# A change to a kernel

A Trainium2 kernel in raw Bass. Each change is traced through the code before it is run; then its result is given, and at the end why.

## The inputs

The reference program's inputs, by name, type and shape:

~~~text
L0_attn_x: float32 [8, 1024, 128]
L0_attn_W_in: float32 [512, 128]
L0_attn_conv_w: float32 [256, 4]
L0_attn_conv_b: float32 [256]
L0_attn_W_x: float32 [96, 256]
L0_attn_W_dt: float32 [256, 64]
L0_attn_b_dt: float32 [256]
L0_attn_A_log: float32 [256, 16]
L0_attn_Dp: float32 [256]
L0_attn_W_out: float32 [128, 256]
L0_ffn_Wqkv: float32 [384, 128]
L0_ffn_bqkv: float32 [384]
L0_ffn_Wo: float32 [128, 128]
L0_ffn_bo: float32 [128]
L0_ffn_g1: float32 [128]
L0_ffn_be1: float32 [128]
L0_ffn_g2: float32 [128]
L0_ffn_be2: float32 [128]
L0_ffn_Wg: float32 [8, 128]
L0_ffn_W1: float32 [8, 128, 512]
L0_ffn_b1: float32 [8, 512]
L0_ffn_W2: float32 [8, 512, 128]
L0_ffn_b2: float32 [8, 128]
~~~

## The kernel

This version passes the check below. Parts that the changes do not touch are left out, as marked.

~~~python
from contextlib import ExitStack
import concourse.bass as bass
from concourse import mybir
ALU = mybir.AluOpType
ACT = mybir.ActivationFunctionType
AX = mybir.AxisListType
F32 = mybir.dt.float32
BF16 = mybir.dt.bfloat16
I32 = mybir.dt.int32
P = 128
SEQS, LENGTH, D = 8, 1024, 128
DI, NST, RANK, TAPS = 256, 16, 64, 4
HEADS, HD, EXPERTS, DF = 4, 32, 8, 512
EPS = 1e-5
LINEAR_FROM = 30.0
HALF = 512
STEPS = SEQS * LENGTH // HALF
CH = DI // P
TT = HALF // P
RING = 4
CM_RING = 8
GROUPS, GT = 16, 4
BLK = 32
BLKS = P // BLK
POS = BLK // SEQS
CAP = SEQS * LENGTH + P
# ... lines 27 to 29 left out
EARLY_FOLDS = EXPERTS
# ... lines 31 to 33 left out
def mamba(nc, sem, carrier, banks, pairs, sel, ident, half_neg, x, xt, w_in_t, conv_rows, per_channel, w_x_t, w_dt_t, w_out_t, x1, c_rows, rs, late_loads, s_late,
          biases, bias_parts, biases_in, bias_chain, w, arena, front, S, v_rows):
    ctx = ExitStack()
    def sb(name, shape, dt=F32):
        return ctx.enter_context(nc.sbuf_tensor(name, shape, dt))
    with ctx:
        ps_y, ps_bx = banks[0:2], banks[2:6]
        m1, m0 = banks[6:8]
# ... lines 42 to 56 left out
        eps = sb("eps", [P, TT])
# ... lines 58 to 60 left out
        rstd = sb("rstd", [P, TT, BLK])
        xnT = sb("xnT", [P, 2, TAPS - 1 + HALF])
        dbc = sb("dbc", [P, HALF])
        sp = front["xT"].rearrange("p (c l) -> p c l", c=CH)
        def both(first, second):
            return [first.rearrange("p (a b) -> p a b", a=second.shape[1]), second[:, :, :]]
        xc = both(front["qT"], sb("xc", [P, CH, HALF]))
        xd = sb("xd", [P, CH, HALF])
        zsT = sb("zsT", [P, 2, TT, DI])
        delta = both(front["xg"], sb("delta", [P, CH, HALF]))
        u = both(front["xn"], sb("u", [P, CH, HALF]))
        uT = both(front["vs"], sb("uT", [P, TT, DI]))
# ... lines 73 to 112 left out
        s_z = sem("z_ready")
# ... lines 114 to 573 left out
        def _(act):
# ... lines 575 to 588 left out
            def t_scale(t):
                act.wait_ge(s_trstd, 2 * t + 2)
                for j in range(TT):
                    i = act.activation(yg[:, 1, j * P:(j + 1) * P], m0[:, j * P:(j + 1) * P], ACT.Copy,
                                       scale=trstd[:, j:j + 1])
# ... lines 594 to 599 left out
            def f_xc(f):
# ... lines 601 to 603 left out
                for c in range(CH):
                    act.wait_ge(s_xc_mm, 2 * f + 1 + c)
                    act.activation(xc[parity(f)][:, c, :], bank_xc(f, c)[:, :], ACT.Silu,
                                   bias=cb[:, c:c + 1]).then_inc(s_xc, 1)
# ... lines 608 to 649 left out
            def decay(g, n):
# ... lines 651 to 655 left out
                for c in range(CH):
                    e = act.activation(abuf[:, n % RING, c, :], delta[parity(g)][:, c, :], ACT.Exp,
                                       scale=aneg[:, c, n:n + 1])
                e.then_inc(s_a, 1)
            def scaled(g, n):
# ... lines 661 to 665 left out
                for j in range(TT):
                    i = act.activation(ub[:, n // 2 % 2, j, :], uT[parity(g)][:, j, :], ACT.Copy,
                                       scale=bT[:, parity(g), j, n:n + 1])
# ... lines 669 to 682 left out
            def norm_ahead(j):
# ... lines 684 to 687 left out
                for i in range(TT):
                    c = (j * TT + i) * D
                    a = act.activation(front["xn"][:, c:c + D], front["xg"][:, c:c + D], ACT.Identity,
                                       bias=front["shift"][:, i:i + 1], scale=front["rstd"][:, i:i + 1])
                a.then_inc(S["b_normed"], 1)
            def copy_k(j):
                act.wait_ge(S["kz_cleared"], 16 * (j + 1))
                act.wait_ge(S["k_projected"], j + 1)
                kz = quarters[:, j, 0:TT * HEADS * P].rearrange("p (i h k) -> p i h k", i=TT, h=HEADS)
# ... lines 697 to 708 stand in the diff
                    norm_ahead(0)
                if n == 12:
                    norm_ahead(1)
                if n == 15:
                    act.wait_ge(S["b_transposed"], 2)
                    act.wait_ge(s_delta, STEPS)
                    act.activation(front["xT"][:, HALF:2 * HALF], m1[:, :], ACT.Copy).then_inc(S["xT_copied"], 1)
                if n == 6:
                    act.wait_ge(S["b_transposed"], 1)
                    act.wait_ge(s_delta, STEPS)
                    act.activation(front["xT"][:, 0:HALF], m1[:, :], ACT.Copy).then_inc(S["xT_copied"], 1)
                if n == 8:
# ... lines 721 to 727 stand in the diff
            def step(g):
# ... lines 729 to 788 left out
        def _(dve):
# ... lines 790 to 879 left out
            def gap_of_norm():
                dve.wait_ge(s_late, 16 * len(late_loads))
                dve.tensor_tensor(w["gap"][:, :], w["norm1"][:, 1:2], w["norm1"][:, 0:1], ALU.subtract).then_inc(S["gap_chain"], 1)
                dve.wait_ge(S["gap_chain"], 1)
                dve.tensor_scalar(w["gap"][:, :], w["gap"][:, :], 1.0 / D, None, ALU.mult).then_inc(S["gap_chain"], 1)
            def fold_w1(e):
                dve.wait_ge(S["weights_summed"], e + 1)
                dve.scalar_tensor_tensor(out=w["w1"][:, e, :], in0=w["w1"][:, e, :], scalar=w["norm1"][:, 0:1],
                                         in1=ps_bx[e % 4][:, :], op0=ALU.mult, op1=ALU.add).then_inc(S["w1_folded"], 1)
            def v_ahead():
# ... lines 890 to 899 stand in the diff
                if n == 4:
# ... lines 901 to 1030 left out
                pool.tensor_tensor(front["rstd"][:, :], front["vare"][:, :], half_neg[:, :], ALU.pow).then_inc(S["b_rstd"], 1)
                pool.wait_ge(S["b_rstd"], 2 * j + 1)
                pool.tensor_tensor(front["shift"][:, :], front["nmean"][:, :], front["rstd"][:, :], ALU.mult)\
# ... lines 1034 to 1101 left out
def attention(nc, sem, carrier, banks, pairs, sel, ident, half_neg, w, shared, x1, v_rows, routed, expert_loads, sb, arena, front, S):
    ps_s, ps_p, ps_to, ps_ot = banks[0:4]
    a1 = banks[4]
    a0, a2 = banks[6:8]
# ... lines 1106 to 1111 stand in the diff
    xg, xn = (front["xg"].rearrange("p (a i d) -> p a i d", a=2, i=GT),
              front["xn"].rearrange("p (a i d) -> p a i d", a=2, i=GT))
    stat, mv, rstd, shift = (front[n] for n in ("stat", "mv", "rstd", "shift"))
# ... lines 1115 to 1120 stand in the diff
    vbd = halves[:, 2:4, 0:GT * BLKS * P].rearrange("p a (i b d) -> p a i b d", i=GT, b=BLKS)
    xb = sb("xb", [P, DEEP, GT, D])
    mx = sb("mx", [P, GT * HEADS])
    sub = sb("sub", [P, GT * HEADS, BLK])
# ... lines 1125 to 1127 left out
    rs = sb("rs", [P, GT * HEADS])
    o = sb("o", [P, GT, D])
    oT = sb("oT", [P, GT, P])
    r1 = sb("r1", [P, 2, GT, D])
# ... lines 1132 to 1138 stand in the diff
    part_of_d = sb("one_over_d", [P, 1])
    consts_l = sb("logit_constants", [P, 2, EXPERTS])
    lx = sb("logits_of_x", [P, DEEP, GT, EXPERTS])
    lsum = sb("logits_unscaled", [P, 2, GT, EXPERTS])
# ... lines 1143 to 1171 left out
    after = sb("place_after_done", [P, 1])
# ... lines 1173 to 1178 left out
    def due(s, q):
        j = (s - q) // 4
# ... lines 1181 to 1186 stand in the diff
        return [j for j in due(s, q) if j >= made]
    def sync(sp):
# ... lines 1189 to 1194 stand in the diff
                sp.sem_inc(carrier, 1)
            sp.dma_start(xg[:, j % 2, :, :].rearrange("p i d -> p (i d)"), x1_g[j]).then_inc(S[f"xg_loaded{j % 2}"], 16)
        def load_pk(j):
            if j >= DEEP:
                sp.wait_ge(S[f"rows_scattered{j % DEEP}"], 16 * GT * (j // DEEP))
                sp.sem_inc(carrier, 1)
            if j == GROUPS // 2:
                sp.wait_ge(S["x1_stored"], 16 * STEPS)
                sp.sem_inc(carrier, 1)
            for i in range(GT):
                sp.dma_start(pk[:, j % DEEP, i, D:2 * D], x1_g[j][:, :, i * D:(i + 1) * D])\
                  .then_inc(S[f"pk_x1_loaded{j % DEEP}"], 16)
        def store_v(j):
            sp.wait_ge(S["v_copied"], j + 1)
            sp.sem_inc(carrier, 1)
            if j >= 2:
# ... lines 1211 to 1216 stand in the diff
            if j < 2:
                sp.wait_ge(S["cleared"], j + 1)
# ... lines 1219 to 1237 left out
        def slot(s):
            if s == -9:
                load_x(2)
# ... lines 1241 to 1246 stand in the diff
                load_v(0)
            for j in later(s, 1, 1):
                load_v(j)
            for j in due(s, 12):
# ... lines 1251 to 1255 left out
        return slot
# ... lines 1257 to 1262 stand in the diff
                mm = pe.transpose(a0[:, i * P:(i + 1) * P], xn[:, j % 2, i, :], ident[:, :])
            mm.then_inc(S["b_transposed"], 1)
        def project_qk(j):
            pe.wait_ge(S["xT_copied"], j + 1)
# ... lines 1267 to 1276 stand in the diff
            mm.then_inc(S["v_projected"], 1)
        def scores(j):
            if j == 0:
                pe.wait_ge(S["masks_made"], 2)
            else:
                pe.wait_ge(S["max_subtracted"], j)
# ... lines 1283 to 1289 stand in the diff
                    mm = pe.matmul(ps_s[c, i * P:(i + 1) * P], qT[:, j % 2, i * P + b * BLK:i * P + (b + 1) * BLK],
                                   kz[:, j % 2, i, :, c], start=False, stop=i == GT - 1)
            mm.then_inc(S["scores"], 1)
# ... lines 1293 to 1347 left out
        def fold_gate(part):
# ... lines 1349 to 1353 left out
            pe.wait_ge(S["gap_chain"], 4)
# ... lines 1355 to 1358 left out
            pe.matmul(a2[:, 3 * EXPERTS:4 * EXPERTS], w["norm1"][:, 1:2].broadcast_to([P, P]), w["wg"][:, :],
                      start=True, stop=True)
            for i in range(GT):
# ... lines 1362 to 1367 stand in the diff
                pe.matmul(a2[:, 2 * P:2 * P + EXPERTS], ones[:, :], cum_h[:, :], start=True, stop=True).then_inc(S["table_summed"], 1)
            elif part == 1:
                pe.wait_ge(S["early_chain"], 1)
                pe.matmul(a2[:, 2 * P:2 * P + EXPERTS], ones[:, :], more[:, :], start=True, stop=True)\
# ... lines 1372 to 1379 left out
        def late_table(part):
# ... lines 1381 to 1386 left out
            else:
                left = TILES - EARLY_TILES
                pe.wait_ge(S["table_chain"], TABLE_STEPS - 1)
                for i in range(2):
                    mm = pe.transpose(a2[0:1, i * P:i * P + left], cols[0:left, i:i + 1], ident[0:left, 0:left])
                mm.then_inc(S["table_summed"], 1)
# ... lines 1393 to 1398 stand in the diff
                sum_values(j)
            for j in due(s, 10):
# ... lines 1401 to 1419 left out
            if s == 83:
# ... lines 1421 to 1426 stand in the diff
            act.activation(out[:, :], out[:, :], ACT.Exp, scale=-0.5).then_inc(s_out, 1)
        def b_root(j):
# ... lines 1429 to 1434 stand in the diff
            if j >= 1:
# ... lines 1436 to 1438 left out
        def norm1(j):
            act.wait_ge(S["r1_rstd"], 3 * j + 3)
            if j >= DEEP:
                act.wait_ge(S[f"rows_scattered{j % DEEP}"], 16 * GT * (j // DEEP))
            for i in range(GT):
                a = act.activation(pk[:, j % DEEP, i, 0:D], r1[:, j % 2, i, :], ACT.Identity, bias=shift1[:, i:i + 1],
                                   scale=rstd1[:, i:i + 1])
            a.then_inc(S["r1_normed"], 1)
        def copy_xT(j):
            act.wait_ge(S["b_transposed"], j + 1)
            if j >= 1:
                act.wait_ge(S["v_projected"], j)
            act.activation(xT[:, :], a0[:, :], ACT.Copy).then_inc(S["xT_copied"], 1)
        def copy_q(j):
# ... lines 1453 to 1465 stand in the diff
                act.wait_ge(S["probs_transposed"], j - 1)
                act.wait_ge(S["summed"], j - 1)
            act.activation(pr[:, j % 2, :, :], sub[:, :, :].rearrange("p (i h) k -> p i (h k)", h=HEADS), ACT.Exp, scale=SCALE)\
# ... lines 1469 to 1475 left out
        def copy_oT(j):
            act.wait_ge(S["o_transposed"], j + 1)
            if j >= 1:
# ... lines 1479 to 1485 stand in the diff
                exponent(j)
            for j in later(s, -4, 2):
                copy_xT(j)
            for j in due(s, 8):
                copy_oT(j)
# ... lines 1491 to 1496 stand in the diff
                r1_root(j)
            for j in due(s, 15):
                norm1(j)
        return slot
    def vector(dve):
# ... lines 1502 to 1510 left out
        def less_mean(out, mean, root, s_out, before, s_used, j):
            dve.wait_ge(s_out, before + 2)
            dve.wait_ge(s_used, j)
# ... lines 1514 to 1519 stand in the diff
        def b_stats(j):
# ... lines 1521 to 1544 stand in the diff
            dve.tensor_reduce(mx[:, :], sc, AX.X, ALU.max).then_inc(S["max_found"], 1)
# ... lines 1546 to 1548 left out
            dve.tensor_tensor(sub[:, :, :], sc, mx[:, :].unsqueeze(2).broadcast_to([P, GT * HEADS, BLK]),
                              ALU.subtract).then_inc(S["max_subtracted"], 1)
# ... lines 1551 to 1564 left out
        def residual(j):
            dve.wait_ge(S["attn_projected"], j + 1)
# ... lines 1567 to 1584 stand in the diff
                dve.wait_ge(S["r1_rstd"], 3 * j)
            stats(lambda i: r1[:, j % 2, i, :], stat1, mv1, S["r1_stats"], j)
# ... lines 1587 to 1618 left out
        def fold_gate_columns():
            scale = w["norm1"][:, 0:1]
            dve.tensor_scalar(gate[:, :], w["wg"][:, :], scale, None, ALU.mult)
            dve.memset(eps1[:, :], EPS)
            dve.memset(part_of_d[:, :], 1.0 / D).then_inc(S["gap_chain"], 1)
        def fold_gate(part):
            if part == 0:
                dve.wait_ge(S["weights_summed"], EARLY_FOLDS + 1)
                dve.tensor_tensor(w["wqk"][:, 3 * D:], gate[:, :], a2[:, 0:EXPERTS], ALU.subtract)\
                   .then_inc(S["gap_chain"], 1)
            else:
                dve.wait_ge(S["weights_summed"], EARLY_FOLDS + 2)
# ... lines 1631 to 1648 stand in the diff
            dve.memset(onesr[:, :], 1.0)
            dve.tensor_copy(region_parts[:, :], shared["split"][0:2, :])
            dve.memset(cum_h[:, :], 0.0).then_inc(S["kz_cleared"], 1)
            dve.wait_ge(S["kz_cleared"], 33)
# ... lines 1653 to 1688 left out
        def late_table(part):
# ... lines 1690 to 1719 left out
            else:
                left = TILES - EARLY_TILES
                dve.wait_ge(S["table_summed"], 6)
                dve.tensor_copy(shared["tiles"][0:1, :, EARLY_TILES:],
                                a2[0:1, 0:2 * P].rearrange("p (i t) -> p i t", i=2)[:, :, 0:left]).then_inc(chain, 1)
        def slot(s):
            if s == -9:
                fold_gate_columns()
            for j in due(s, 6):
                norm_o(j)
# ... lines 1730 to 1736 stand in the diff
                logits_of_o(j)
                r1_stats(j)
            for j in due(s, 13):
                r1_shift(j)
            for j in later(s, -9, 2):
# ... lines 1742 to 1744 left out
            for j in due(s, 18):
                place(j)
            for j in later(s, -11, 2):
# ... lines 1748 to 1753 stand in the diff
                clear_small()
# ... lines 1755 to 1763 left out
    def gpsimd(pool):
# ... lines 1765 to 1767 left out
        pool.affine_select(out=before[:, :], in_=before[:, :], compare_op=ALU.is_gt, fill=0.0, base=0,
                           pattern=[[1, P]], channel_multiplier=-1).then_inc(S["masks_made"], 1)
        pool.memset(padrow[:, 0:2 * D], 0.0).then_inc(S["masks_made"], 1)
        pool.tensor_copy(padrow[:, 2 * D:].bitcast(I32), shared["ids"][:, GT * GROUPS:]).then_inc(S["masks_made"], 1)
        def row(i):
            return w["rows"][:, i, :].unsqueeze(1).broadcast_to([P, GT, D])
        def norm_part(j):
            pool.wait_ge(S["b_rstd"], roots(j + 1))
# ... lines 1776 to 1790 stand in the diff
            pool.wait_ge(S["r1_rstd"], 3 * j + 2)
            if j >= 2:
                pool.wait_ge(S["one_hot"], j - 1)
            pool.tensor_tensor(lg[:, j % 2, :, :], lsum[:, j % 2, :, :],
                               rstd1[:, :].unsqueeze(2).broadcast_to([P, GT, EXPERTS]), ALU.mult).then_inc(S["lg_ready"], 1)
            pool.wait_ge(S["lg_ready"], 2 * j + 1)
            pool.tensor_tensor(lg[:, j % 2, :, :], lg[:, j % 2, :, :],
                               consts_l[:, 1:2, :].broadcast_to([P, GT, EXPERTS]), ALU.add).then_inc(S["lg_ready"], 1)
# ... lines 1799 to 1827 left out
def experts(nc, sem, banks, sel, ident, half_neg, w, shared, carrier, routed, out, sb, arena, R):
    RINGS = 8
# ... lines 1830 to 1835 left out
    rows = arena[:, :].rearrange("p (r i d) -> p r i d", r=RINGS, i=4)
    yT = sb("d_yT", [P, YT_RING, P])
    w1 = sb("w1_of_tile", [P, W1_RING, DF])
    hT = sb("hT", [P, 2, DF // P, P])
    scaled = sb("rows_scaled", [P, 4, D])
# ... lines 1841 to 1846 left out
    stat_a = sb("d_stat_a", [P, 4, 6])
# ... lines 1848 to 1858 stand in the diff
    def tiles_of(q):
        return min(4, WORK - 4 * q)
    def due(s, slot):
        q = (s - slot) // 4
        return [q] if (s - slot) % 4 == 0 and 0 <= q < QUADS else []
# ... lines 1864 to 1926 left out
    def tensor(pe):
        e = []
        def turn_y(t):
# ... lines 1930 to 1934 left out
            if t == 0:
                pe.wait_ge(R["q_copied"], GROUPS)
            else:
                pe.wait_ge(S["yT_copied"], t)
            pe.transpose(ps_yt[:, 0:P], rows[:, q % RINGS, i, 0:D], ident[:, :])\
              .then_inc(S["y_transposed"], 1)
# ... lines 1941 to 1946 stand in the diff
            pe.wait_ge(S["yT_copied"], t + 1)
# ... lines 1948 to 1952 left out
        def outward(t):
            q, i = divmod(t, 4)
# ... lines 1955 to 1961 stand in the diff
                e.extend(quad_of(0, q, mybir.EngineType.PE, EXPERTS - 1))
                if q < 3:
                    pe.wait_ge(R[("o_ready", "oT_copied", "lsum_ready")[q]], GROUPS)
                else:
                    pe.wait_ge(S["stats_a"], STATS[0] * (q - 3) + 1)
# ... lines 1967 to 1983 left out
    def scalar(act):
# ... lines 1985 to 1990 left out
        def relu(t):
            act.wait_ge(S["hidden_summed"], t + 1)
            if t >= 2:
                act.wait_ge(S["expert_summed"], t - 1)
            act.activation(hT[:, t % 2, :, :], ps_h[t % 2][:, :].rearrange("p (k t) -> p k t", t=P), ACT.Relu)\
               .then_inc(S["hidden_ready"], 1)
        def root(n, s_stats, s_out, s_used, q):
# ... lines 1998 to 2005 stand in the diff
        def norm_b(q, half):
            if half == 0:
                act.wait_ge(S["roots_b"], ROOT_STEPS[1] * (q + 1))
                if q >= 2:
                    act.wait_ge(S["res_ready"], 2 * (q - 1))
            for i in range(2 * half, min(2 * half + 2, tiles_of(q))):
                a = act.activation(z_out[:, q % 2, i, :], z[:, q % 2, i, :], ACT.Identity,
                                   bias=shift[:, i:i + 1], scale=rstd[1][:, i:i + 1])
# ... lines 2014 to 2028 left out
    def vector(dve):
# ... lines 2030 to 2046 left out
        def add_rows(q):
            n = tiles_of(q)
            dve.wait_ge(S["expert_summed"], 4 * q + n)
            dve.wait_ge(S["rows_scaled"], q + 1)
            dve.tensor_tensor(summed[:, 0:n, :], ps_f[q % 3][:, 0:n * D].rearrange("p (i d) -> p i d", i=n),
                              scaled[:, 0:n, :], ALU.add).then_inc(S["stats_a"], 1)
        def stats_a(q):
            dve.wait_ge(S["stats_a"], STATS[0] * q + 1)
            stats(lambda i: summed[:, i, :], stat_a, mv_a, S["stats_a"], STATS[0] * q + 1, S["roots_a"], 0, q)
        def centre_and_weigh(q):
# ... lines 2057 to 2063 stand in the diff
            dve.wait_ge(S["zg_ready"], q + 1)
            if q >= 2:
# ... lines 2066 to 2072 stand in the diff
            stats(lambda i: z[:, q % 2, i, :], stat_b, mv_b, S["stats_b"], STATS[1] * q, S["roots_b"], 1, q)
        def add_x1(q):
            n = tiles_of(q)
            dve.wait_ge(S["z_out_ready"], q + 1)
            if q >= 2:
                dve.wait_ge(S[f"out_scattered{q % 2}"], 64 * (q // 2))
            dve.tensor_copy(tokens[:, q % 2, 0:n], rows[:, q % RINGS, 0:n, 2 * D].bitcast(I32)).then_inc(S["res_ready"], 1)
# ... lines 2080 to 2087 stand in the diff
                add_x1(q)
            for q in due(s, 8):
# ... lines 2090 to 2098 left out
    def gpsimd(pool):
# ... lines 2100 to 2108 left out
        def scale_rows(q):
# ... lines 2110 to 2113 left out
            else:
# ... lines 2115 to 2121 stand in the diff
                scale_rows(q)
            for i in range(4):
                for q in due(s, 13 + i):
# ... lines 2125 to 2131 stand in the diff
    rs = nc.dram_tensor("rstd_rows", [STEPS, TAPS - 1 + HALF], F32, kind="Internal").ap()
    v_rows = nc.dram_tensor("v_rows", [2, GT * P, D], F32, kind="Internal").ap()
    routed = nc.dram_tensor("routed", [EXPERTS * CAP + P, ROW], F32, kind="Internal").ap()
    with ExitStack() as ctx:
        def sb(name, shape, dt=F32):
            return ctx.enter_context(nc.sbuf_tensor(name, shape, dt))
# ... lines 2138 to 2140 left out
        banks = [pairs[i // 2][:, i % 2, :] for i in range(8)]
# ... lines 2142 to 2150 stand in the diff
        idt = sb("idt", [P, ids.shape[1]], I32)
        at, shared = 0, {"ids": idt, "tiles": sb("tiles_of_experts", [1, 2, TILES], I32)}
# ... lines 2153 to 2159 stand in the diff
        w["w1"], w["gap"] = sb("w_1", [P, EXPERTS, DF]), sb("shift_less_scale", [P, 1])
        late.append((w["w1"][:, :, :], w1.rearrange("e p f -> p e f")))
        arena = sb("rows_or_blocks", [P, 8 * 4 * ROW])[:, :]
        front = {n: sb(t, [P, 2 * GT * D])[:, :] for n, t in
                 (("xg", "xg_or_delta"), ("xn", "xn_or_u"), ("vs", "vs_or_uT"), ("qT", "qT_or_xc"), ("xT", "xT_or_softplus"))}
        front.update({n: sb("b_" + n, [P, GT]) for n in ("vare", "rstd", "nmean", "shift")})
        front.update(x1t=sb("x1t", [P, GT, D]), stat=sb("b_stat", [P, GT, 6]), mv=sb("b_mv", [P, GT, 2]), mask_l=sb("mask_l", [POS, P], BF16),
                     mask_r=sb("mask_r", [POS, GT * HEADS, BLK], BF16))
# ... lines 2168 to 2175 stand in the diff
            pk_x1_loaded2 pk_x1_loaded3 route_chain one_hot carried ranks_counted
            row_ids ids_copied dest_ready rows_scattered0 rows_scattered1 rows_scattered2 rows_scattered3
            table_summed experts_loaded early_chain table_chain pad_scattered"""
        S = {n: sem("B_" + n) for n in names.split()}
        mamba(nc, sem, carrier, banks, pairs, sel, ident, half_neg, x, xt, w_in_t, conv_rows, per_channel, w_x_t, w_dt_t, w_out_t, x1, c_rows, rs, late, s_late,
              w["biases"], w["bias_parts"], biases, bias_chain, w, arena, front, S, v_rows)
        w["w2"] = sb("w_2", [P, EXPERTS, DF // P, D])
# ... lines 2183 to 2219 left out
def kernel(**inputs):
# ... lines 2221 to 2229 left out
    cols = {"order": np.tile(EXPERTS - np.arange(EXPERTS), (P, 1)),
            "region": np.tile(CAP * np.arange(EXPERTS), (P, 1)),
            "split": np.tile(np.arange(EXPERTS), (P, 1)) * np.where(p == 0, CAP - P, np.where(p == 1, P, 0))[:, None],
# ... lines 2233 to 2237 left out
    arrays = {
# ... lines 2239 to 2241 left out
        "conv_rows": a["L0_attn_conv_w"].T.reshape(-1),
        "per_channel": np.concatenate([blocks("L0_attn_" + n) for n in ("conv_b", "Dp", "A_log")], 1),
        "w_x_t": a["L0_attn_W_x"].T,
# ... lines 2245 to 2255 stand in the diff
        "w2": a["L0_ffn_W2"],
# ... lines 2257 to 2266 left out
~~~

## The check

Each version is built for the chip and then run in the instruction-level simulator with its race detector on. The run must end, and the outputs must be finite and agree with the reference within bounds. A version can fail by a data race, a semaphore race, a deadlock, NaN or inf, wrong values, a read of memory that it has not written, or a refusal by the build. The simulator fills memory that was never written with NaN and refuses most reads of bytes that still belong to an earlier tile.

## Change 1, to the kernel above

~~~diff
--- before.py
+++ after.py
@@ -697,12 +697,12 @@
                 for h in range(HEADS):
                     r = slice(h * HD, (h + 1) * HD)
                     act.activation(kz[r, :, h, :], m1[r, :].rearrange("p (w k) -> p w k", w=TT),
-                                   ACT.Identity, bias=w["bqk"][r, 1:2]).then_inc(S["k_copied"], 1)
+                                   ACT.Identity, bias=w["bqkv"][r, 1:2]).then_inc(S["k_copied"], 1)
             def copy_second_q():
                 act.wait_ge(S["q_projected"], 2)
                 act.wait_ge(s_u, STEPS - 1)
                 act.wait_ge(s_dbc, STEPS - 1)
-                act.activation(front["qT"][:, HALF:2 * HALF], m1[:, :], ACT.Identity, bias=w["bqk"][:, 0:1])\
+                act.activation(front["qT"][:, HALF:2 * HALF], m1[:, :], ACT.Identity, bias=w["bqkv"][:, 0:1])\
                    .then_inc(S["q_copied"], 1)
             def ahead(n):
                 if n == 4:
@@ -721,7 +721,7 @@
                     act.wait_ge(S["q_projected"], 1)
                     act.wait_ge(s_u, STEPS - 1)
                     act.wait_ge(s_dbc, STEPS - 1)
-                    act.activation(front["qT"][:, 0:HALF], m1[:, :], ACT.Identity, bias=w["bqk"][:, 0:1])\
+                    act.activation(front["qT"][:, 0:HALF], m1[:, :], ACT.Identity, bias=w["bqkv"][:, 0:1])\
                        .then_inc(S["q_copied"], 1)
                 if n == 10:
                     copy_k(0)
@@ -890,10 +890,7 @@
                 dve.wait_ge(S["v_projected"], 1)
                 dve.wait_ge(s_ub, (STEPS - 1) * (NST // 2))
                 dve.wait_ge(s_bx, PE_MADE * (STEPS - 1))
-                dve.tensor_tensor(front["vs"].rearrange("p (a i d) -> p a i d", a=2, i=TT)[:, 0],
-                                  m1[:, :].rearrange("p (w d) -> p w d", w=TT),
-                                  w["rows"][:, 0, :].unsqueeze(1).broadcast_to([P, TT, D]), ALU.add)\
-                   .then_inc(S["v_copied"], 1)
+                dve.tensor_copy(front["vs"][:, 0:HALF], m1[:, :]).then_inc(S["v_copied"], 1)
             def ahead(n):
                 if n == 2:
                     stats_ahead(0)
@@ -1106,6 +1103,7 @@
     o_pair, v_pair = pairs[0], pairs[2]
     WIDE = D + EXPERTS
     DEEP = 4
+    POOL_TILES = 2
     mask_l, mask_r = front["mask_l"], front["mask_r"]
     before = sb("before", [P, P], BF16)
     ones = sb("ones", [P, P], BF16)
@@ -1115,6 +1113,7 @@
     xT = front["xT"][:, 0:GT * P]
     xT_second = front["xT"][:, GT * P:2 * GT * P]
     qT = front["qT"].rearrange("p (a q) -> p a q", a=2)
+    kT = sb("kT", [P, GT * P])
     halves = arena[:, :].rearrange("p (a x) -> p a x", a=4)
     kz = halves[:, 0:2, 0:GT * HEADS * P].rearrange("p a (i h k) -> p a i h k", i=GT, h=HEADS)
     vs = front["vs"].rearrange("p (a i d) -> p a i d", a=2, i=GT)
@@ -1132,7 +1131,7 @@
     stat1 = sb("b_stat1", [P, GT, 6])
     mv1 = sb("b_mv1", [P, GT, 2])
     rstd1 = sb("b_rstd1", [P, GT])
-    eps1 = sb("b_eps", [P, 1])
+    eps1 = w["eps"] = sb("b_eps", [P, 1])
     shift1 = sb("b_shift1", [P, GT])
     gate = sb("gate_folded", [P, EXPERTS])
     gap = w["gap"]
@@ -1181,6 +1180,8 @@
         return [j] if (s - q) % 4 == 0 and 0 <= j < GROUPS else []
     def roots(groups):
         return 2 * min(groups, 2) + 3 * max(groups - 2, 0)
+    def k_copies(groups):
+        return HEADS * min(groups, 2) + max(groups - 2, 0)
     def wide(pair):
         return pair[:, :, 0:2 * WIDE].rearrange("p h (i d) -> p h i d", i=2)
     def later(s, q, made):
@@ -1189,6 +1190,9 @@
         def load_x(j):
             if j >= 2:
                 sp.wait_ge(S["b_normed"], j - 1)
+                sp.sem_inc(carrier, 1)
+            if j >= 4:
+                sp.wait_ge(S["xn_by_pool"], j - 3)
                 sp.sem_inc(carrier, 1)
             if j == GROUPS // 2:
                 sp.wait_ge(S["x1_stored"], 16 * STEPS)
@@ -1211,6 +1215,15 @@
                 sp.wait_ge(S[f"vbd_loaded{j % 2}"], 16 * HEADS * (j // 2))
                 sp.sem_inc(carrier, 1)
             sp.dma_start(v_rows[j % 2].rearrange("(i p) d -> p i d", p=P), vs[:, j % 2, :, :]).then_inc(S["v_stored"], 16)
+        def place_k(j):
+            sp.wait_ge(S["k_copied"], k_copies(j + 1))
+            sp.sem_inc(carrier, 1)
+            sp.wait_ge(S["scores"], j - 1)
+            sp.sem_inc(carrier, 1)
+            for h in range(HEADS):
+                r = slice(h * HD, (h + 1) * HD)
+                sp.dma_start(kz[r, j % 2, :, h, :], kT[r, :].rearrange("p (w k) -> p w k", w=GT))\
+                  .then_inc(S["k_placed"], 16)
         def load_v(j):
             sp.wait_ge(S["v_stored"], 16 * (j + 1))
             sp.sem_inc(carrier, 1)
@@ -1241,6 +1254,8 @@
                 load_x(3)
             for j in later(s, -13, 4):
                 load_x(j)
+            for j in later(s, -2, 2):
+                place_k(j)
             for j in later(s, 0, 1):
                 store_v(j)
             if s == -9:
@@ -1257,6 +1272,8 @@
     def tensor(pe):
         def turn_x(j):
             pe.wait_ge(S["b_normed"], j + 1)
+            if j >= 2:
+                pe.wait_ge(S["xn_by_pool"], j - 1)
             if j >= 1:
                 pe.wait_ge(S["q_copied"], j)
             for i in range(GT):
@@ -1267,10 +1284,13 @@
             pe.matmul(a0[:, :], w["wqk"][:, 0:D], xT[:, :], start=True, stop=True).then_inc(S["q_projected"], 1)
             if j >= 1:
                 pe.wait_ge(S["lx_ready"], j)
+                pe.wait_ge(S["v_copied"], j)
             pe.matmul(a1[:, :], w["wqk"][:, D:2 * D], xT[:, :], start=True, stop=True).then_inc(S["k_projected"], 1)
         def project_v(j):
-            pe.wait_ge(S["k_copied"], HEADS * (j + 1))
+            pe.wait_ge(S["k_copied"], k_copies(j + 1))
             pe.wait_ge(S["lx_ready"], j)
+            if j >= 2:
+                pe.wait_ge(S["v_copied"], j)
             for i in range(GT):
                 mm = pe.matmul(wide(v_pair)[:, i // 2, i % 2, :], (xT_second if j == 1 else xT)[:, i * P:(i + 1) * P], w["wqk"][:, 2 * D:],
                                start=True, stop=True)
@@ -1283,7 +1303,10 @@
             if j >= 3:
                 pe.wait_ge(S["lsum_ready"], j - 2)
             pe.matmul(ps_s[:, :], mask_l[:, :], mask_r[:, :, :], start=True, stop=False)
-            pe.wait_ge(S["k_copied"], HEADS * (j + 1))
+            if j < 2:
+                pe.wait_ge(S["k_copied"], k_copies(j + 1))
+            else:
+                pe.wait_ge(S["k_placed"], 16 * HEADS * (j - 1))
             for i in range(GT):
                 for b in range(BLKS):
                     c = slice(b * BLK, (b + 1) * BLK)
@@ -1362,6 +1385,10 @@
                 mm = pe.matmul(wide(v_pair)[:, i // 2, i % 2, D:], xT[:, i * P:(i + 1) * P], centred,
                                start=True, stop=True)
             mm.then_inc(S["weights_summed"], 1)
+        def project_value_bias():
+            pe.wait_ge(S["gap_chain"], 5)
+            pe.matmul(a2[:, P:P + WIDE], w["bqkv"][:, 2:3].broadcast_to([P, P]), w["wo"][:, :], start=True, stop=True)\
+              .then_inc(S["weights_summed"], 1)
         def early_table(part):
             if part == 0:
                 pe.wait_ge(S["carried"], 2 * EARLY_GROUPS)
@@ -1393,6 +1420,8 @@
         def slot(s):
             if s in (-5, -4):
                 fold_gate(s + 5)
+            if s == -3:
+                project_value_bias()
             for j in due(s, 0):
                 scores(j)
             for j in due(s, 5):
@@ -1421,6 +1450,15 @@
                 late_table(2)
         return slot
     def scalar(act):
+        def b_norm(j):
+            act.wait_ge(S["b_rstd"], roots(j + 1))
+            if j >= 2:
+                act.wait_ge(S["b_transposed"], j - 1)
+                act.wait_ge(S["xb_ready"], j - 1)
+            for i in range(POOL_TILES, GT):
+                a = act.activation(xn[:, j % 2, i, :], xg[:, j % 2, i, :], ACT.Identity,
+                                   bias=shift[:, i:i + 1], scale=rstd[:, i:i + 1])
+            a.then_inc(S["b_normed"], 1)
         def root(out, var, s_out, before):
             act.activation(out[:, :], var, ACT.Ln, bias=eps1[:, 0:1]).then_inc(s_out, 1)
             act.wait_ge(s_out, before + 1)
@@ -1429,6 +1467,8 @@
             act.wait_ge(S["b_stats"], 2 * j + 2)
             act.wait_ge(S["gap_chain"], 3)
             act.wait_ge(S["b_normed"], j)
+            if j >= 3:
+                act.wait_ge(S["xn_by_pool"], j - 2)
             root(rstd, mv[:, :, 1], S["b_rstd"], roots(j))
         def r1_root(j):
             act.wait_ge(S["r1_stats"], 2 * j + 2)
@@ -1453,13 +1493,12 @@
             act.wait_ge(S["q_projected"], j + 1)
             if j >= 2:
                 act.wait_ge(S["scores"], j - 1)
-            act.activation(qT[:, j % 2, :], a0[:, :], ACT.Identity, bias=w["bqk"][:, 0:1]).then_inc(S["q_copied"], 1)
+            act.activation(qT[:, j % 2, :], a0[:, :], ACT.Identity, bias=w["bqkv"][:, 0:1]).then_inc(S["q_copied"], 1)
         def copy_k(j):
             act.wait_ge(S["k_projected"], j + 1)
-            for h in range(HEADS):
-                r = slice(h * HD, (h + 1) * HD)
-                act.activation(kz[r, j % 2, :, h, :], a1[r, :].rearrange("p (w k) -> p w k", w=GT),
-                               ACT.Identity, bias=w["bqk"][r, 1:2]).then_inc(S["k_copied"], 1)
+            if j >= 3:
+                act.wait_ge(S["k_placed"], 16 * HEADS * (j - 2))
+            act.activation(kT[:, :], a1[:, :], ACT.Identity, bias=w["bqkv"][:, 1:2]).then_inc(S["k_copied"], 1)
         def exponent(j):
             act.wait_ge(S["max_subtracted"], j + 1)
             if j >= 2:
@@ -1479,7 +1518,15 @@
                 act.wait_ge(S["attn_projected"], j)
             act.activation(oT[:, :, :], ps_ot[:, :].rearrange("p (i q) -> p i q", i=GT), ACT.Copy)\
                .then_inc(S["oT_copied"], 1)
+        def copy_v(j):
+            act.wait_ge(S["v_projected"], j + 1)
+            if j >= 2:
+                act.wait_ge(S["v_stored"], 16 * (j - 1))
+            act.activation(vs[:, j % 2, :, :].rearrange("p (h i) d -> p h i d", h=2), wide(v_pair)[:, :, :, 0:D], ACT.Copy)\
+               .then_inc(S["v_copied"], 1)
         def slot(s):
+            for j in later(s, -1, 1):
+                copy_v(j)
             for j in due(s, 4):
                 copy_pT(j)
             for j in due(s, 2):
@@ -1491,6 +1538,8 @@
             for j in later(s, -3, 2):
                 copy_q(j)
                 copy_k(j)
+            for j in later(s, -6, 2):
+                b_norm(j)
             for j in later(s, -10, 2):
                 b_root(j)
             for j in due(s, 12):
@@ -1514,6 +1563,8 @@
             dve.scalar_tensor_tensor(out=out[:, :], in0=mean, scalar=-1.0, in1=root[:, :],
                                      op0=ALU.mult, op1=ALU.mult).then_inc(s_out, 1)
         def b_shift(j):
+            if j >= 3:
+                dve.wait_ge(S["xn_by_pool"], j - 2)
             less_mean(shift, mv[:, :, 0], rstd, S["b_rstd"], roots(j), S["b_normed"], j)
         def r1_shift(j):
             less_mean(shift1, mv1[:, :, 0], rstd1, S["r1_rstd"], 3 * j, S["r1_normed"], j)
@@ -1521,24 +1572,17 @@
             dve.wait_ge(S[f"xg_loaded{j % 2}"], 16 * (j // 2 + 1))
             dve.wait_ge(S["b_rstd"], roots(j))
             stats(lambda i: xg[:, j % 2, i, :], stat, mv, S["b_stats"], j)
-        def copy_v(j):
-            dve.wait_ge(S["v_projected"], j + 1)
-            if j >= 2:
-                dve.wait_ge(S["v_stored"], 16 * (j - 1))
-            for h in range(2):
-                i = dve.tensor_tensor(vs[:, j % 2, 2 * h:2 * h + 2, :], wide(v_pair)[:, h, :, 0:D],
-                                      w["rows"][:, 0, :].unsqueeze(1).broadcast_to([P, 2, D]), ALU.add)
-            i.then_inc(S["v_copied"], 1)
         def logits_of_x(j):
             if j == 0:
                 dve.wait_ge(S["weights_summed"], EARLY_FOLDS + 2)
-                dve.wait_ge(S["gap_chain"], 6)
+                dve.wait_ge(S["gap_chain"], 8)
+            else:
+                dve.wait_ge(S["v_projected"], j + 1)
             if j >= DEEP:
                 dve.wait_ge(S["lsum_ready"], j - DEEP + 1)
-            for h in range(2):
-                i = dve.tensor_tensor(lx[:, j % DEEP, 2 * h:2 * h + 2, :], wide(v_pair)[:, h, :, D:],
-                                      consts_l[:, 0:1, :].broadcast_to([P, 2, EXPERTS]), ALU.add)
-            i.then_inc(S["lx_ready"], 1)
+            dve.tensor_tensor(lx[:, j % DEEP, :, :].rearrange("p (h i) e -> p h i e", h=2), wide(v_pair)[:, :, :, D:],
+                              consts_l[:, 0:1, :].unsqueeze(1).broadcast_to([P, 2, 2, EXPERTS]), ALU.add)\
+               .then_inc(S["lx_ready"], 1)
         def less_max(j):
             sc = ps_s[:, :].rearrange("p (h k) -> p h k", k=BLK)
             dve.wait_ge(S["scores"], j + 1)
@@ -1567,18 +1611,16 @@
             dve.wait_ge(S["xb_ready"], j + 1)
             if j >= 2:
                 dve.wait_ge(S["r1_normed"], j - 1)
-            for h in range(2):
-                i = dve.tensor_tensor(r1[:, j % 2, 2 * h:2 * h + 2, :], wide(o_pair)[:, h, :, 0:D],
-                                      xb[:, j % DEEP, 2 * h:2 * h + 2, :], ALU.add)
-            i.then_inc(S["r1_ready"], 1)
+            dve.tensor_tensor(r1[:, j % 2, :, :].rearrange("p (h i) d -> p h i d", h=2), wide(o_pair)[:, :, :, 0:D],
+                              xb[:, j % DEEP, :, :].rearrange("p (h i) d -> p h i d", h=2), ALU.add)\
+               .then_inc(S["r1_ready"], 1)
         def logits_of_o(j):
             dve.wait_ge(S["lx_ready"], j + 1)
             if j >= 2:
                 dve.wait_ge(S["lg_ready"], 2 * (j - 2) + 1)
-            for h in range(2):
-                i = dve.tensor_tensor(lsum[:, j % 2, 2 * h:2 * h + 2, :], wide(o_pair)[:, h, :, D:],
-                                      lx[:, j % DEEP, 2 * h:2 * h + 2, :], ALU.add)
-            i.then_inc(S["lsum_ready"], 1)
+            dve.tensor_tensor(lsum[:, j % 2, :, :].rearrange("p (h i) e -> p h i e", h=2), wide(o_pair)[:, :, :, D:],
+                              lx[:, j % DEEP, :, :].rearrange("p (h i) e -> p h i e", h=2), ALU.add)\
+               .then_inc(S["lsum_ready"], 1)
         def r1_stats(j):
             dve.wait_ge(S["r1_ready"], j + 1)
             if j >= 1:
@@ -1631,18 +1673,24 @@
                 dve.tensor_copy(w["wo"][:, D:], a2[:, EXPERTS:2 * EXPERTS]).then_inc(S["gap_chain"], 1)
                 dve.tensor_copy(consts_l[:, :, :], a2[:, 2 * EXPERTS:4 * EXPERTS].rearrange("p (i e) -> p i e", i=2))\
                    .then_inc(S["gap_chain"], 1)
-                logits_of_x(0)
+        def add_value_bias():
+            dve.wait_ge(S["gap_chain"], 6)
+            dve.wait_ge(S["weights_summed"], EARLY_FOLDS + 3)
+            dve.tensor_tensor(w["rows"][:, 0, :], w["rows"][:, 0, :], a2[:, P:P + D], ALU.add)\
+               .then_inc(S["gap_chain"], 1)
+            dve.tensor_tensor(consts_l[:, 0, :], consts_l[:, 0, :], a2[:, P + D:P + WIDE], ALU.add)\
+               .then_inc(S["gap_chain"], 1)
         def split_second_biases():
             chain, parts, second = S["gap_chain"], w["bias_parts"][:, DF:], w["biases"][:, DF:]
-            dve.tensor_tensor(second, second, w["rows"][0:EXPERTS, 3, :], ALU.add).then_inc(chain, 1)
-            dve.wait_ge(chain, 7)
+            dve.tensor_tensor(second, second, w["rows"][0:EXPERTS, 2, :], ALU.add).then_inc(chain, 1)
+            dve.wait_ge(chain, 9)
             dve.tensor_copy(parts[0:EXPERTS, :], second).then_inc(chain, 1)
-            dve.wait_ge(chain, 8)
+            dve.wait_ge(chain, 10)
             dve.tensor_tensor(bres[:, :], second, parts[0:EXPERTS, :], ALU.subtract).then_inc(chain, 1)
-            dve.wait_ge(chain, 9)
+            dve.wait_ge(chain, 11)
             dve.tensor_copy(bmid[:, :], bres[:, :]).then_inc(chain, 1)
             dve.tensor_copy(parts[32:32 + EXPERTS, :], bres[:, :]).then_inc(chain, 1)
-            dve.wait_ge(chain, 11)
+            dve.wait_ge(chain, 13)
             dve.tensor_tensor(parts[64:64 + EXPERTS, :], bres[:, :], bmid[:, :], ALU.subtract).then_inc(chain, 1)
         def clear_small():
             dve.memset(done[:, EXPERTS:], 0.0)
@@ -1730,7 +1778,6 @@
             for j in due(s, 1):
                 less_max(j)
             for j in later(s, -1, 1):
-                copy_v(j)
                 logits_of_x(j)
             for j in due(s, 11):
                 residual(j)
@@ -1748,6 +1795,9 @@
                 b_stats(j)
             if s in (-5, -4):
                 fold_gate(s + 5)
+            if s == -3:
+                add_value_bias()
+                logits_of_x(0)
             if s == 11:
                 split_second_biases()
             if s == 9:
@@ -1776,15 +1826,19 @@
             pool.wait_ge(S["b_transposed"], j - 1)
             pool.wait_ge(S["xb_ready"], j - 1)
             pool.sem_inc(carrier, 1)
-            for i in range(GT):
+            for i in range(POOL_TILES):
                 a = pool.tensor_scalar(xn[:, j % 2, i, :], xg[:, j % 2, i, :], rstd[:, i:i + 1], shift[:, i:i + 1],
                                        ALU.mult, ALU.add)
-            a.then_inc(S["b_normed"], 1)
+            a.then_inc(S["xn_by_pool"], 1)
         def with_bias(j):
             pool.wait_ge(S["b_normed"], j + 1)
+            if j == 0:
+                pool.wait_ge(S["gap_chain"], 7)
+            if j >= 2:
+                pool.wait_ge(S["xn_by_pool"], j - 1)
             if j >= DEEP:
                 pool.wait_ge(S["r1_ready"], j - DEEP + 1)
-            pool.tensor_tensor(xb[:, j % DEEP, :, :], xn[:, j % 2, :, :], row(1), ALU.add)\
+            pool.tensor_tensor(xb[:, j % DEEP, :, :], xn[:, j % 2, :, :], row(0), ALU.add)\
                 .then_inc(S["xb_ready"], 1)
         def scale_logits(j):
             pool.wait_ge(S["lsum_ready"], j + 1)
@@ -1848,11 +1902,11 @@
     mv_a = sb("d_mv_a", [P, 4, 2])
     stat_b = sb("d_stat_b", [P, 4, 6])
     mv_b = sb("d_mv_b", [P, 4, 2])
-    eps = sb("d_eps", [P, 1])
+    eps = w["eps"]
     rstd = [sb(f"d_rstd_{c}", [P, 4]) for c in "ab"]
     shift = sb("d_shift_b", [P, 4])
     names = """w1_loaded0 w1_loaded1 w1_loaded2 w1_loaded3 y_transposed yT_copied hidden_summed
-        hidden_ready expert_summed eps_set rows_scaled stats_a stats_b roots_a roots_b zg_ready z_ready z_out_ready
+        hidden_ready expert_summed rows_scaled stats_a stats_b roots_a roots_b zg_ready z_ready z_out_ready
         res_ready out_scattered0 out_scattered1"""
     S = {n: sem("D_" + n) for n in names.split()}
     s_rows = [sem(f"D_rows_loaded{i}") for i in range(4)]
@@ -1941,6 +1995,7 @@
         def hidden(t):
             if t == 0:
                 pe.wait_ge(R["lx_ready"], GROUPS)
+                pe.wait_ge(R["v_copied"], GROUPS)
             if t >= 2:
                 pe.wait_ge(S["hidden_ready"], t - 1)
             pe.wait_ge(S[f"w1_loaded{t % W1_RING}"], 16 * (t // W1_RING + 2))
@@ -1955,7 +2010,7 @@
             if t == 0:
                 pe.wait_ge(R["early_chain"], EARLY_STEPS)
                 pe.wait_ge(R["experts_loaded"], 16)
-                pe.wait_ge(R["gap_chain"], 12)
+                pe.wait_ge(R["gap_chain"], 14)
             if t == EARLY_TILES:
                 pe.wait_ge(R["table_chain"], TABLE_STEPS)
             if i == 0:
@@ -1998,8 +2053,6 @@
             act.wait_ge(s_stats, STATS[n] * (q + 1))
             if q >= 1:
                 act.wait_ge(s_used, q)
-            if q == 0:
-                act.wait_ge(S["eps_set"], 1)
             act.activation(rstd[n][:, :], (mv_a, mv_b)[n][:, :, 1], ACT.Ln, bias=eps[:, 0:1]).then_inc(s_out, 1)
             act.wait_ge(s_out, ROOT_STEPS[n] * q + 1)
             act.activation(rstd[n][:, :], rstd[n][:, :], ACT.Exp, scale=-0.5).then_inc(s_out, 1)
@@ -2057,7 +2110,7 @@
             dve.wait_ge(S["stats_a"], STATS[0] * (q + 1))
             for i in range(tiles_of(q)):
                 b = dve.scalar_tensor_tensor(out=zg[:, i, :], in0=summed[:, i, :], scalar=mv_a[:, i, 0:1],
-                                             in1=w["rows"][:, 4, :], op0=ALU.subtract, op1=ALU.mult)
+                                             in1=w["rows"][:, 3, :], op0=ALU.subtract, op1=ALU.mult)
             b.then_inc(S["zg_ready"], 1)
         def scale_and_shift(q):
             dve.wait_ge(S["roots_a"], ROOT_STEPS[0] * (q + 1))
@@ -2066,7 +2119,7 @@
                 dve.wait_ge(S["z_out_ready"], q - 1)
             for i in range(tiles_of(q)):
                 b = dve.scalar_tensor_tensor(out=z[:, q % 2, i, :], in0=zg[:, i, :], scalar=rstd[0][:, i:i + 1],
-                                             in1=w["rows"][:, 5, :], op0=ALU.mult, op1=ALU.add)
+                                             in1=w["rows"][:, 4, :], op0=ALU.mult, op1=ALU.add)
             b.then_inc(S["z_ready"], 1)
         def stats_b(q):
             dve.wait_ge(S["z_ready"], q + 1)
@@ -2080,8 +2133,6 @@
             dve.tensor_tensor(res[:, q % 2, 0:n, :], z_out[:, q % 2, 0:n, :], rows[:, q % RINGS, 0:n, D:2 * D], ALU.add)\
                .then_inc(S["res_ready"], 1)
         def slot(s):
-            if s == -4:
-                dve.memset(eps[:, :], EPS).then_inc(S["eps_set"], 1)
             for q in due(s, 11):
                 less_mean(q)
             for q in due(s, 13):
@@ -2115,7 +2166,7 @@
                 pool.wait_ge(s_rows[q % 4], 16 * sum(tiles_of(r) for r in range(q % 4 or 4, q + 1, 4)))
                 pool.wait_ge(S["stats_a"], STATS[0] * (q - 1) + 1)
             pool.tensor_tensor(scaled[:, 0:n, :], rows[:, q % RINGS, 0:n, 0:D],
-                               w["rows"][:, 2, :].unsqueeze(1).broadcast_to([P, n, D]), ALU.mult)\
+                               w["rows"][:, 1, :].unsqueeze(1).broadcast_to([P, n, D]), ALU.mult)\
                 .then_inc(S["rows_scaled"], 1)
         def slot(s):
             for q in due(s, 3):
@@ -2125,7 +2176,7 @@
                     scatter(q, i)
         return slot
     return sync, tensor, scalar, vector, gpsimd
-def build(nc, x, xt, w_in_t, conv_rows, per_channel, w_x_t, w_dt_t, w_out_t, wqkv_t, bqk, wo_t, wo_rows, wg_t, rows, biases, norm1, w1, w2,
+def build(nc, x, xt, w_in_t, conv_rows, per_channel, w_x_t, w_dt_t, w_out_t, wqkv_t, bqkv, wo_t, wo_rows, wg_t, rows, biases, norm1, w1, w2,
           consts, ids, out):
     x1 = nc.dram_tensor("x1_rows", [SEQS * LENGTH, D], F32, kind="Internal").ap()
     c_rows = nc.dram_tensor("c_rows", [2, NST, HALF], F32, kind="Internal").ap()
@@ -2142,9 +2193,9 @@
         sel = sb("sel", [96, EXPERTS, P], BF16)
         ident = sb("ident", [P, P])
         half_neg = sb("half_neg", [P, 4])
-        w = {"wqk": sb("w_qkv", [P, 3 * D + EXPERTS]), "bqk": sb("b_qk", [P, 2]), "wo": sb("w_o", [P, D + EXPERTS]),
+        w = {"wqk": sb("w_qkv", [P, 3 * D + EXPERTS]), "bqkv": sb("b_qkv", [P, 3]), "wo": sb("w_o", [P, D + EXPERTS]),
              "wo_rows": sb("w_o_rows", [P, D]),
-             "wg": sb("w_g", [P, EXPERTS]), "rows": sb("row_params", [P, 6, D]),
+             "wg": sb("w_g", [P, EXPERTS]), "rows": sb("row_params", [P, 5, D]),
              "biases": sb("biases", [EXPERTS, DF + D]), "bias_parts": sb("bias_parts", [96, DF + D], BF16),
              "norm1": sb("norm1_cols", [P, 3])}
         table = sb("table", [P, consts.shape[1]])
@@ -2153,7 +2204,7 @@
         for name, n in TABLE:
             shared[name] = table[:, at:at + n]
             at += n
-        late = [(w["wqk"][:, 0:3 * D], wqkv_t), (w["bqk"][:, :], bqk), (w["wo"][:, 0:D], wo_t), (w["wo_rows"][:, :], wo_rows), (w["wg"][:, :], wg_t),
+        late = [(w["wqk"][:, 0:3 * D], wqkv_t), (w["bqkv"][:, :], bqkv), (w["wo"][:, 0:D], wo_t), (w["wo_rows"][:, :], wo_rows), (w["wg"][:, :], wg_t),
                 (w["rows"][:, :, :].rearrange("p i d -> p (i d)"), rows.partition_broadcast(P)),
                 (table[:, :], consts), (idt[:, :], ids),
                 (w["norm1"][:, :], norm1)]
@@ -2168,8 +2219,8 @@
         carrier = sem("waits_carried")
         s_late = sem("late_weights_loaded")
         bias_chain = sem("biases_split")
-        names = """masks_cleared masks_made cleared kz_cleared x1_stored xg_loaded0 xg_loaded1 b_stats b_variance b_rstd b_normed
-            b_transposed xT_copied q_projected k_projected q_copied k_copied v_projected v_copied v_stored vbd_loaded0 vbd_loaded1
+        names = """masks_cleared masks_made cleared kz_cleared x1_stored xg_loaded0 xg_loaded1 b_stats b_variance b_rstd b_normed xn_by_pool
+            b_transposed xT_copied q_projected k_projected q_copied k_copied k_placed v_projected v_copied v_stored vbd_loaded0 vbd_loaded1
             xb_ready gap_chain weights_summed w1_folded scores max_found max_subtracted probs_ready probs_transposed pT_copied values_summed summed sums_inverted
             o_ready o_transposed oT_copied
             attn_projected r1_ready r1_stats r1_rstd lx_ready lsum_ready lg_ready r1_normed pk_x1_loaded0 pk_x1_loaded1
@@ -2245,11 +2296,11 @@
         "w_dt_t": np.concatenate([a["L0_attn_W_dt"].T, a["L0_attn_b_dt"][None]], 0),
         "w_out_t": a["L0_attn_W_out"].T,
         "wqkv_t": a["L0_ffn_Wqkv"].T,
-        "bqk": a["L0_ffn_bqkv"][0:2 * D].reshape(2, D).T,
+        "bqkv": a["L0_ffn_bqkv"].reshape(3, D).T,
         "wo_t": a["L0_ffn_Wo"].T,
         "wo_rows": a["L0_ffn_Wo"],
         "wg_t": a["L0_ffn_Wg"].T,
-        "rows": np.concatenate([a["L0_ffn_bqkv"][2 * D:]] + [a["L0_ffn_" + n] for n in ("bo", "g1", "be1", "g2", "be2")]),
+        "rows": np.concatenate([a["L0_ffn_" + n] for n in ("bo", "g1", "be1", "g2", "be2")]),
         "biases": np.concatenate([a["L0_ffn_b1"], a["L0_ffn_b2"]], 1),
         "norm1": np.stack([a["L0_ffn_g1"], a["L0_ffn_be1"], a["L0_ffn_bo"]], 1),
         "w1": a["L0_ffn_W1"],
~~~

### Trace

1. The hunks in order.
- Mamba: `bqk` becomes `bqkv`; `v_ahead` becomes a plain copy into `vs[:, 0:HALF]`.
- Attention names: `POOL_TILES`, `kT` [128, 512], shared `eps1`, `k_copies`.
- SP: `load_x` gains `xn_by_pool`; `place_k` moves K by DMA into `kz`.
- PE: new waits in `turn_x`, `project_qk`, `project_v`, `scores`; new `project_value_bias` into `a2[:, 128:264]`.
- ACT: `b_norm` for tiles 2..3, one-piece `copy_k`, `copy_v`.
- DVE: loses `copy_v`, merges half-pair operations, gains `add_value_bias`; `gap_chain` thresholds rise by two.
- Pool: norms tiles 0..1; `with_bias` uses row 0.
- Experts: shared eps, row indices reduced by one, `v_copied` and `gap_chain` 14 awaited.
- Host: `bqkv` [128, 3], five rows.

2. Is the bias rearrangement algebraically right? `a["L0_ffn_bqkv"].reshape(3, D).T` gives columns q, k, v. The matmul with column 2 broadcast to 128 columns yields sum over k of bv[k]·wo[k, n] on every output partition. Columns 0..127 of `wo` hold Wo transposed; columns 128..135 hold the folded gate. `rows[:, 0]` (now bo) gains the first part and `consts_l[:, 0]` the second. A constant added to every value passes through normalised probabilities unchanged; names such as `sums_inverted` point to that normalisation, whose lines are left out. Row moves 1→0, 2→1, 3→2, 4→3 and 5→4 match the list bo, g1, be1, g2, be2. The values agree.

3. `gap_chain` by hand: `gap_of_norm` gives 2, `fold_gate_columns` 3, part 0 gives 4, the `wo` copy 5, the constants 6. `add_value_bias` gives 7 and 8. `split_second_biases` gives 9; wait 9, then 10; wait 10, then 11; wait 11, then 12 and 13; wait 13, then 14. Experts wait for 14, so the old 12 moved by exactly two. `logits_of_x(0)` waits for 8 and follows `add_value_bias` in the same DVE slot. The first `with_bias` waits for 7 before reading row 0. `weights_summed` reaches EARLY_FOLDS + 3, as awaited.

4. What touches `a2` around `pe.wait_ge(S["gap_chain"], 5)`? Increment 5 belongs to the `wo` copy. DVE then reads `a2[:, 16:32]` for `consts_l`, increment 6. PE may write columns 128..263 meanwhile. The bytes are disjoint, but the bank and all quadrants coincide. The Trainium skill's PSUM page says overlapping engine accesses to one bank and quadrant collide even at different addresses. Nothing printed orders the constants read before this matmul. The DVE read is 16 columns, while PE still has 128 columns of fp32 weights to load after its wait, so actual overlap is unlikely but not excluded by order. This stays open as a possible B. Bytewise, the `start=True` matmul clears bits rather than data and harms no earlier group, because nothing later accumulates onto what those groups left in the 0..31 columns.

5. Does `a2[:, 256:264]` clash with `early_table`? That table also writes 256..263. Part 0 waits for `carried` of finished groups, whose logits descend from `logits_of_x(0)`, after increment 8. The DVE read is finished by then.

6. V path for groups 1, 2 and 15. `project_v(1)` waits for `k_copies(2)` = 8 and `lx_ready` 1. ACT `copy_v(1)` waits for `v_projected` 2, and `logits_of_x(1)` for the same. Group 2 needs `v_copied` 2 and `lx_ready` 2 before either `project_qk` overwrites bank 4 or `project_v` overwrites banks 4 and 5. Group 15 needs 15 of each. Experts then await 16 of each. Group 0 increments `v_copied` on DVE and group 1 on ACT: can they swap? Group 1 needs `lx_ready` 1, which DVE gives after `v_ahead`, and DVE is FIFO. The order holds.

7. ACT reads columns 0..127 and 136..263 of banks 4 and 5; DVE reads 128..135 and 264..271 of them. Both start on the same `v_projected` value. Bytes are disjoint and both accesses are reads, so no data dependence is lost. The same PSUM page includes read against read in its collision rule, so this is a second open bank concern, recurring for groups 1 to 15. Whether the check counts a read pair is not settled by the printed code.

8. K path. `copy_k(2)` raises `k_copied` to 9. `place_k(2)` waits for 9 and `scores` 1, so group 0 has finished with half 0. Its four DMAs raise `k_placed` to 64; `scores(2)` waits for 64. `copy_k(3)` waits for 64 before overwriting `kT`. For 15, `copy_k` waits for 832 and `scores` for 896 = 64·14. A partial sum cannot be filled by the next group: its DMAs need `copy_k`, which awaits the full previous count. Each DMA writes 32 partitions, [32, 4, 128], on both sides; the zeros outside the head blocks stay.

9. Could those waits form a cycle? ACT copies K at 4j-3, SP places at 4j-2 and PE scores at 4j. The `scores` count SP wants is from 4j-8, and the placement ACT wants is from 4j-6. All edges point backward. ACT's V copy at 4j-1 needs PE's V projection, whose slot line is left out; its printed waits, K copied at 4j-3 and earlier V and logits, are earlier work.

10. Split norm. Pool counts groups from 2, so after group j it reads j-1. `turn_x(j)` and `with_bias(j)` want j-1; `b_root(j)` and `b_shift(j)` want j-2, first at j=3; `load_x(j)` wants j-3, first at j=4, for group j-2. Each accompanies the corresponding `b_normed` wait. ACT writes `xn` only after `b_transposed` and `xb_ready` reach j-1, so both earlier readers are done. The tile ranges 0..1 and 2..3 cover all four.

11. Does `with_bias(0)` waiting for 7 close a loop? The DVE chain to 7 needs PE folding and late weights. Norms 0 and 1 came from ACT ahead of time. The first Pool norm is group 2, and ACT's counterpart is at slot 2, after DVE's slot -3. No printed edge returns to Pool.

12. Shared `eps`: written at -9 before increment 3, and `b_root` waits for 3 before experts' ACT work. Removing `eps_set` removes its wait, name and memset together. The experts call is left out, but its `R` comes from attention, and its `w` is the dict of `build` in which attention sets `w["eps"]`.

13. Operand legality: the merged DVE operands are [128, 2, 2, 128] or [128, 2, 2, 8], with at most one PSUM input. `unsqueeze(1)` turns [P, 1, 8] into [P, 1, 1, 8], which broadcasts correctly. ACT `Copy` and `Identity` read PSUM and write SBUF. SBUF grows by 2048 bytes for `kT` and shrinks by 512 for the row; the full total cannot be formed.

14. Weighing: counts, buffer reuse and values close. The riskiest new byte access is `kz` by DMA, closed by `pe.wait_ge(S["k_placed"], 16 * HEADS * (j - 1))`. What remains is bank sharing at disjoint columns: the possible `a2` overlap, and the paired reads of `v_pair`. A bank conflict is the main alternative, since neither is ordered by a semaphore. With no overlapping bytes unordered, a pass is somewhat more likely.

Verdict before the run: it passes the check (chance of passing: 60 in 100).

### Result

The version failed with a data race.

~~~text
PsumBankConflict: PSUM bank conflict (core 0): PE WRITE(bank_pair3) and the earlier DVE READ(bank_pair3) both use PSUM bank 7, partitions 0-31, and nothing orders them: the earlier instruction is DVE instruction #815 and engine PE is only synchronized with DVE instructions through #814.
Prior Instruction I-21193 : DVE TensorCopy out=[dt.float32@logit_constants_set:[[16, 128], [1, 16]]] in=[dt.float32@bank_pair3_set+528:[[1024, 128], [1, 16]]]  update:S[B_gap_chain]++1
Current Instruction I-15061 :  PE Matmult wait:S[B_gap_chain]>=5 out=[dt.float32@bank_pair3_set+640:[[1024, 128], [1, 136]]] in=[dt.float32@w_o_set:[[136, 128], [1, 136]], dt.float32@b_qkv_set+2:[[3, 128], [0, 128]]] start_tensor_calc=True stop_tensor_calc=True tile_size=(128, 128) tile_position=(0, 0)  update:S[B_weights_summed]++1
~~~

## Trying a fix

Step 4 found it: the DVE TensorCopy at `bank_pair3_set+528` gives `gap_chain` 6, but the PE Matmult at `+640` waits for 5, so #815 is unordered. PE needs 6. Step 7's paired `v_pair` reads are the same slip; DVE should await ACT's `v_copied`.

~~~diff
--- before.py
+++ after.py
@@ -1387,5 +1387,5 @@
             mm.then_inc(S["weights_summed"], 1)
         def project_value_bias():
-            pe.wait_ge(S["gap_chain"], 5)
+            pe.wait_ge(S["gap_chain"], 6)
             pe.matmul(a2[:, P:P + WIDE], w["bqkv"][:, 2:3].broadcast_to([P, P]), w["wo"][:, :], start=True, stop=True)\
               .then_inc(S["weights_summed"], 1)
@@ -1578,5 +1578,5 @@
                 dve.wait_ge(S["gap_chain"], 8)
             else:
-                dve.wait_ge(S["v_projected"], j + 1)
+                dve.wait_ge(S["v_copied"], j + 1)
             if j >= DEEP:
                 dve.wait_ge(S["lsum_ready"], j - DEEP + 1)
~~~

DVE reaches `gap_chain` 6 before anything that needs the new matmul, so the PE wait cannot form a cycle and orders the whole constants read. Awaiting `v_copied` also covers `v_projected`, and the next ACT increment is held by `lx_ready` through PE. The new risk is a slot cycle between ACT and DVE, though `copy_v` comes first in its ACT slot; a bank conflict hidden so far is the larger one. Chance of passing: 77 in 100.

The patched version passed the check.

The run confirms that the two waits together pass; it does not test either hunk alone, and the patched version was not run on a chip. Waiting for `gap_chain` 6 cures the reported fault. The `v_copied` wait also orders the reads of banks 4 and 5, though no run shows the check stopping there. The patch gives up the overlap of the bias matmul with the constants copy, and of ACT's V copy with DVE's logits.

## Why change 1 failed

The message and the Trainium skill's PSUM page judge two engines by bank and 32-partition quadrant, not by address. Before the change, no bias matmul stood beside the constants copy, and DVE did both the V copy and the logits, in its own order.

A chip is exposed too: the page reports `PSUM_COLLISION`, and wrong data for a read that meets a write. Whether these short accesses would meet in time is not run.

The trace in hindsight. Step 4 had the pair, the right counts and no ordering edge, yet left it as "unlikely but not excluded by order". Step 14 then chose a pass on "With no overlapping bytes unordered", which swaps the bank rule that step 4 had cited for a byte rule. The missing edge, that bank rule and a check that fails a version for a race were enough to forecast the failure.

Step 7 raised the second pair and likewise left it open, and step 14 set it aside by the same byte rule. The PSUM page includes read against read, and the patched version orders that pair by `v_copied`; no run shows whether the check needs it. The recounts of `gap_chain`, `k_copied` 9, `k_placed` 832 and 896, and the slots hold.

To carry over. When a change adds a matmul into a PSUM bank that another engine is still reading, check that its wait covers the last read of that bank and quadrant, not only the producer of its own operands. An unordered pair of accesses by two different engines to one bank and 32-partition quadrant is a fault even at disjoint columns.
